# A change to a kernel

A Trainium2 kernel in raw Bass. Each change is traced through the code before it is run; then its result is given, and at the end why.

## The inputs

From the reference program:

~~~python
kernel_name = 'mk_decoder_postln_d2_seqx_r4_e1c7a7'
~~~

The reference program's inputs, by name, type and shape:

~~~text
x: float32 [8, 256, 256]
ctx_1024: float32 [8, 120, 256]
mask_BxSxS2_ik0: int32 [8, 256, 120]
L0_attn_W_Q: float32 [16, 64, 256]
L0_attn_W_K: float32 [16, 64, 256]
L0_attn_W_V: float32 [16, 64, 256]
L0_attn_W_O: float32 [16, 256, 64]
L0_xattn_W: float32 [256, 256]
L0_xattn_b: float32 [256]
L0_ffn_gate_w: float32 [256, 8]
L0_ffn_dense_1_w: float32 [8, 1024, 256]
L0_ffn_dense_1_b: float32 [8, 1024]
L0_ffn_dense_2_w: float32 [8, 256, 512]
L0_ffn_dense_2_b: float32 [8, 256]
L1_attn_Wq: float32 [256, 256]
L1_attn_Wk: float32 [256, 256]
L1_attn_Wv: float32 [256, 256]
L1_attn_gate_w: float32 [256, 256]
L1_attn_gate_b: float32 [256]
L1_attn_p_w: float32 [256, 256]
L1_attn_p_b: float32 [256]
L1_attn_out_w: float32 [256, 256]
L1_attn_out_b: float32 [256]
L1_attn_clock_w: float32 [256, 16]
L1_attn_clock_b: float32 [16]
L1_attn_ln1_g: float32 [256]
L1_attn_ln1_b: float32 [256]
L1_attn_ln2_g: float32 [256]
L1_attn_ln2_b: float32 [256]
L1_attn_mlp_w1: float32 [256, 1024]
L1_attn_mlp_b1: float32 [1024]
L1_attn_mlp_w2: float32 [1024, 256]
L1_attn_mlp_b2: float32 [256]
L1_xattn_Wq: float32 [256, 256]
L1_xattn_Wk: float32 [256, 256]
L1_xattn_Wv: float32 [256, 256]
L1_xattn_Wp: float32 [256, 256]
L1_xattn_bp: float32 [256]
L1_ffn_W_r: float32 [256, 256]
L1_ffn_W_k: float32 [256, 256]
L1_ffn_W_v: float32 [256, 256]
L1_ffn_mu_r: float32 [256]
L1_ffn_mu_k: float32 [256]
~~~

## The kernel

This version passes the check below. Parts that the changes do not touch are left out, as marked.

~~~python
import concourse.bass as bass
from concourse import mybir
from contextlib import ExitStack
import numpy as np
F32 = mybir.dt.float32
I32 = mybir.dt.int32
U32 = mybir.dt.uint32
ALU = mybir.AluOpType
ACT = mybir.ActivationFunctionType
AX = mybir.AxisListType
B, S, D = 8, 256, 256
S2 = 120
P = 128
KD = D // P
GB = 2
G = B // GB
GT = GB * S
NT = GT // P
TILES = B * S // P
# ... lines 20 to 23 left out
NE, FF = 8, 512
# ... lines 25 to 27 left out
SLOT_TILES = 2 * B * S // P + NE - 1
# ... lines 29 to 32 left out
HX, DHX = 4, 64
# ... lines 34 to 38 left out
        self.words = ctx.enter_context(nc.sbuf_tensor("words", [P, self.WORDS], F32))
        self.psum = ctx.enter_context(nc.psum_tensor("bank", [P, 8 * 512], F32))
        self.bank = [self.psum[:, i * 512:(i + 1) * 512] for i in range(8)]
# ... lines 42 to 45 left out
    def sem(self, name):
        s = self.free.pop() if self.free else self.ctx.enter_context(self.nc.semaphore(name))
        self.used.append(s)
        return s
# ... lines 50 to 61 left out
class Norm:
    def __init__(self, mem, name, y=None, product=True, turned=True):
        self.stats = mem.sem(f"{name}_stats")
        self.rstd = mem.sem(f"{name}_rstd")
# ... lines 66 to 69 left out
        if turned:
            self.turned = mem.sem(f"{name}_turned")
# ... lines 72 to 76 left out
        self.inv = mem.take([P, NT])
# ... lines 78 to 81 left out
    last = dve.bn_aggr(n.mv[:, t, :], n.bn[:, t, :])
    if t == NT - 1:
        last.then_inc(n.stats, 1)
def norm_rows(dve, g, n, out):
    dve.drain()
    dve.wait_ge(n.rstd, g + 1)
# ... lines 88 to 90 left out
def norm_rstd(pool, g, n, eps, minus_half):
# ... lines 92 to 95 left out
    pool.tensor_tensor(n.inv[:, :], n.var[:, :], minus_half, ALU.pow).then_inc(n.rstd, 1)
def norm_turn(pe, g, n, rows, banks, ident):
    for t in range(NT):
# ... lines 99 to 103 left out
        last.then_inc(n.turned, 1)
def norm_copy(act, g, n, banks, out):
    for t in range(NT):
        act.wait_ge(n.turned, NT * g + t + 1)
# ... lines 108 to 117 left out
def attention_layers(nc, dram, memory, keep):
    with ExitStack() as ctx:
        sb = memory.take
        bank = memory.bank
        sem = memory.sem
        w1, w2, b1, b2 = keep["experts"]
        ident = keep["ident"]
# ... lines 125 to 128 left out
        gate_w = sb([P, KD, NE])
# ... lines 130 to 136 left out
        negmax, rowsum, inv = (sb([P, SLOTS0, 2, 2]) for _ in range(3))
        memory.mark = max(memory.mark, keep["behind"])
        OH = 2 * NT
# ... lines 140 to 146 left out
        x1, x1t = sb([P, NT, D]), sb([P, KD, GT])
# ... lines 148 to 151 left out
        negx, sumx, invx = (sb([P, NT]) for _ in range(3))
        x2t = sb([P, KD, GT])
# ... lines 154 to 156 left out
        gd, ge, gq = (sb([P, NT]) for _ in range(3))
        lane, earlier, ones = sb([P, P]), sb([P, P]), sb([P, P])
        token, expert, number = sb([P, TILES]), sb([P, NT, NE]), sb([P, SLOT_TILES])
        both, running = sb([P, NT, NE]), sb([P, TILES + 1, NE])
        picked, high = sb([P, 2, NT, NE]), sb([P, 2, NT])
        code, low = sb([P, 2, TILES]), sb([P, 2, TILES])
        length, end, spare = sb([P, NE]), sb([P, NE]), sb([P, NE])
# ... lines 164 to 169 stand in the diff
        weights, xloaded, loaded, const, rowsout = (sem(f"a_{n}") for n in ("weights", "xloaded", "loaded", "const", "rowsout"))
        chunk, ev_act, ev_dve = sem("chunk"), sem("ev_act"), sem("ev_dve")
        scores, shifted, exped, probs = sem("scores"), sem("shifted"), sem("exped"), sem("probs")
# ... lines 173 to 175 left out
        gmm, gread, gdiff, gexp = sem("gmm"), sem("gread"), sem("gdiff"), sem("gexp")
        tables, chosen, counted, ranked = sem("tables"), sem("chosen"), sem("counted"), sem("ranked")
        hotlow, hothigh, lasthigh, placed, gathered, selected, sourced = (sem(n) for n in (
# ... lines 179 to 184 stand in the diff
        TURNS = UNITS // 2 + 3
        THIRDS = 3
        FINAL, HALF0 = G - 1, NT // GB
        HEADS, QUERIED, SUMMED, SCORED = (0, 2), (7, 5), (6, 4), (0, 2)
        TURNED1, TURNED2 = (6, 4), (7, 5)
        SCORES = ((0, 1), (6, 7))
        QK = 2 * PAIRS0
        FIRSTQ = 2 * P
        VC = NT * (E0 // 512)
# ... lines 194 to 201 stand in the diff
            return slice(t * P, (t + 1) * P)
        def weights_of(j):
# ... lines 204 to 216 left out
        def tiles_of(b):
            return range(HALF0 * b, HALF0 * b + HALF0)
        def both_of(n):
            return bank[n][:, :].rearrange("p (k n) -> p k n", k=KD)
        def hot(n):
            quarter = OH // 2
            if n < quarter:
                return firsthots[:, n, :, :]
            if n < 3 * quarter:
                return weighthots[:, n - quarter, :, :]
            if n < 4 * quarter:
                return tokenhots[:, n - 3 * quarter, :, :]
            if n < 6 * quarter:
                return latehots[:, n - 4 * quarter, :, :]
            return (firsthots if n < 7 * quarter else tokenhots)[:, n % quarter, :, :]
        def free_after(n):
            return n - 3 * OH + 1 if n < 3 * OH + OH // 2 else n - 2 * OH + 1
        def x2(g, t):
            return keep["x"][:, NT * g + t, :]
        @block.sync
        def _(sp):
# ... lines 238 to 254 left out
            for g in range(G):
                if g + 1 < G:
                    sp.wait_ge(chunk, NCH * g + NCH)
                    load_x(g + 1)
                else:
                    sp.wait_ge(zcopied, UNITS * G)
                    sp.dma_start(b1[:, :, :], dram["b1"].rearrange("p (e c) -> p e c", e=NE)).then_inc(keep["b1load"], 16)
                    for e in range(EARLY - 1):
                        load_expert(sp, dram, keep, e)
                for t in range(NT):
                    sp.wait_ge(n2.normed, NT * g + t + 1)
                    sp.dma_start(dram["x2"].rearrange("(i p) n -> i p n", p=P)[NT * g + t], x2(g, t)).then_inc(rowsout, 16)
                if g + 1 < G:
# ... lines 268 to 270 left out
                    sp.wait_ge(n2.product, NT * g + NT)
                    load_rest(g + 1)
            sp.wait_ge(placed, OH + OH // 2)
            load_expert(sp, dram, keep, EARLY - 1)
            sp.wait_ge(rowsout, 16 * NT * G)
        @block.gpsimd
        def _(pool):
# ... lines 278 to 299 left out
            pool.nop().then_inc(tables, 1)
            def one_hot(n, both_parts=True):
                r, t = n % 2, n // 2
                if n >= 3 * OH:
                    pool.wait_ge(placed, free_after(n))
                pool.tensor_scalar(hot(n)[:, 0, :], lane[:, :], low[:, r, t:t + 1], None, ALU.is_equal).then_inc(hotlow, 1)
                if both_parts:
                    pool.tensor_scalar(hot(n)[:, 1, :], lane[:, :], code[:, r, t:t + 1], token[:, t:t + 1],
                                       ALU.is_equal, ALU.mult).then_inc(hothigh, 1)
            def last_rstd(n, b):
# ... lines 310 to 313 left out
                pool.tensor_tensor(n.inv[:, h], n.var[:, h], minus_half[:, h], ALU.pow).then_inc(n.rstd, 1)
            for g in range(G):
                for j in range(UNITS):
# ... lines 317 to 322 left out
                    if g == FINAL - 1 and j % 4 == 0:
                        pool.wait_ge(ranked, 1)
                        one_hot(j // 4)
                    if g == FINAL and j % 2 == 0:
                        pool.wait_ge(ranked, 2)
                        one_hot(OH // 2 + j // 2)
                if g < FINAL:
                    norm_rstd(pool, g, n1, eps[:, :], minus_half[:, :])
                    norm_rstd(pool, g, n2, eps[:, :], minus_half[:, :])
            one_hot(OH + 4)
            last_rstd(n1, 0)
            for n in range(OH + 5, 2 * OH):
                one_hot(n)
            pool.wait_ge(ranked, G - 1)
            pool.wait_ge(heads, UNITS * G)
# ... lines 338 to 354 stand in the diff
        @block.tensor
        def _(pe):
            def project(g, c):
                if c == 0:
                    pe.wait_ge(xloaded, 16 * g + 16)
                if g == 0 and c in (0, PAIRS0, QK):
                    pe.wait_ge({0: qweights, PAIRS0: kweights, QK: vweights}[c], 16)
                if g == 0 and c == FIRSTQ // P:
                    pe.wait_ge(restqueries, 16)
                if HALF * g + c // 2 >= 1:
                    pe.wait_ge((ev_act, ev_dve)[c % 2], HALF * g + c // 2)
                for k in range(KD):
                    if c < QK:
                        w, r = (wq if c < PAIRS0 else wk)[:, k, tok(c % PAIRS0)], xt[:, k, :]
                    else:
                        t, h = (c - QK) // 2, (c - QK) % 2
                        w, r = xt[:, k, tok(t)], wv[:, k, h * 512:(h + 1) * 512]
                    last = pe.matmul(bank[c % 2][:, :], w, r, start=k == 0, stop=k == KD - 1)
                last.then_inc(chunk, 1)
# ... lines 374 to 403 left out
            def turn(g, n, rows, banks):
                for t in range(NT):
                    pe.wait_ge(n.normed, NT * g + t + 1)
                    if t >= 2:
                        pe.wait_ge(n.copied, NT * g + t - 1)
                    for k in range(KD):
# ... lines 410 to 415 stand in the diff
                        last = pe.matmul(bank[4 + c][:, :], wx[:, k, tok(c)], x1t[:, k, :], start=k == 0, stop=k == KD - 1)
                    last.then_inc(xmm, 1)
# ... lines 418 to 427 left out
            def tail_turn(g):
                for t in range(NT):
# ... lines 430 to 432 left out
                    pe.transpose(bank[2 + t % 2][0:S2, 0:P], probx[:, t, :], ident[:, :]).then_inc(xtp, 1)
            def tail_sums(g):
                for t in range(NT):
                    pe.wait_ge(xtc, NT * g + t + 1)
                    if t >= 2:
                        pe.wait_ge(n2.added, NT * g + t - 1)
                    pe.matmul(bank[4 + t % 2][:, 0:D], probxt[:, t, :], mem[:, t // 2, :],
                              start=True, stop=True).then_inc(n2.product, 1)
            def tail_gate(g):
                pe.wait_ge(xtc, NT * g + NT)
                for t in range(NT):
                    pe.wait_ge(n2.copied, NT * g + t + 1)
# ... lines 445 to 448 left out
            def count(g):
                pe.wait_ge(chosen, g + 1)
                if g == 0:
                    pe.wait_ge(tables, 1)
                pe.wait_ge(xtc, NT * g + NT)
                pe.matmul(bank[3][:, 0:NT * NE], earlier[:, :], both[:, :, :].rearrange("p t e -> p (t e)"), start=True, stop=False)
                pe.matmul(bank[3][:, 0:NT * NE], ones[:, :], running[:, NT * g:NT * (g + 1), :].rearrange("p t e -> p (t e)"),
                          start=False, stop=True).then_inc(counted, 1)
# ... lines 457 to 466 stand in the diff
                product = bank[HEADS[t // HALF0] + t % HALF0][:, 0:D]
                for m in range(first, end):
# ... lines 469 to 471 left out
            def last_turn(n, b, rows, out):
                for i, t in enumerate(tiles_of(b)):
                    pe.wait_ge(n.normed, NT * FINAL + t + 1)
                    for k in range(KD):
                        last = pe.transpose(bank[out][:, k * S + i * P:k * S + (i + 1) * P], rows(t)[:, tok(k)], ident[:, :])
                last.then_inc(n.turned, 1)
# ... lines 478 to 491 left out
            def last_weights(b):
                for i, t in enumerate(tiles_of(b)):
                    pe.wait_ge(xexp, NT * FINAL + t + 1)
                    last = pe.transpose(bank[HEADS[b] + 1][0:S2, tok(i)], probx[:, t, :], ident[:, :])
                last.then_inc(xtp, 1)
            def last_sums(b):
                pe.wait_ge(xtc, NT * FINAL + b + 1)
# ... lines 499 to 504 stand in the diff
                    for k in range(KD):
                        last = pe.matmul(bank[SCORED[b]][:, i * NE:(i + 1) * NE], x2t[:, k, tok(t)], gate_w[:, k, :],
                                         start=k == 0, stop=k == KD - 1)
                last.then_inc(gmm, 1)
            def last_count(b):
                first = NT * FINAL + HALF0 * b
                counts = bank[SUMMED[b]]
                pe.wait_ge(chosen, FINAL + b + 1)
                pe.matmul(counts[:, 0:HALF0 * NE], earlier[:, :], both[:, HALF0 * b:HALF0 * b + HALF0, :].rearrange("p t e -> p (t e)"),
                          start=True, stop=False)
                last = pe.matmul(counts[:, 0:HALF0 * NE], ones[:, :], running[:, first:first + HALF0, :].rearrange("p t e -> p (t e)"),
                                 start=False, stop=True)
                if b == GB - 1:
                    last = pe.matmul(counts[:, HALF0 * NE:HALF0 * NE + NE], ones[:, :], running[:, TILES, :], start=True, stop=True)
                last.then_inc(counted, 1)
# ... lines 520 to 525 left out
            for g in range(G):
                pe.wait_ge(ev_act, HALF * (g + 1))
                pe.wait_ge(ev_dve, HALF * (g + 1))
                if g >= 1:
                    pe.wait_ge(n2.copied, NT * g)
                    pe.wait_ge(n2.added, NT * g)
                    pe.wait_ge(gread, g)
                    pe.wait_ge(ranked, g)
                for p in range(TURNS):
                    for i in scored_in(p):
                        unit_scores(g, i)
                    for j in headed_in(p):
# ... lines 538 to 545 stand in the diff
                        last_output(0)
                    if g == FINAL and p == TURNS - 3:
                        last_output(1)
                    if g == FINAL and p == TURNS - 2:
                        pe.wait_ge(shifted, UNITS * G)
                        last_turn(n1, 0, lambda t: x1[:, t, :], TURNED1[0])
# ... lines 552 to 559 left out
                for t in range(NT):
                    if t >= 2:
                        pe.wait_ge(n1.added, NT * g + t - 1)
                    for m in range(PAIRS0):
# ... lines 564 to 571 stand in the diff
                    if c == LOGITS:
                        pe.wait_ge(n1.added, NT * g + NT)
                        tail_logits(g)
                    if c == TURNX:
                        tail_turn(g)
                    if c == SUMS:
                        tail_sums(g)
                    if c == TURN2:
                        pe.wait_ge(xshift, NT * g + NT)
                        turn(g, n2, lambda t: x2(g, t), (6, 7))
                    if c == GATE:
# ... lines 583 to 589 stand in the diff
            last_output(3, 0, 6)
            pe.wait_ge(zcopied, UNITS * G)
            last_output(2, 6, 8)
            last_output(3, 6, 8)
            pe.wait_ge(loaded, 16 * LOADS * G)
            last_logits(0)
            last_weights(0)
# ... lines 597 to 617 stand in the diff
        def target(c):
            if c < QK:
                return (qt if c < PAIRS0 else kt)[:, c % PAIRS0, :]
# ... lines 621 to 623 left out
        def _(act):
            def leave(g, c):
                act.wait_ge(chunk, NCH * g + c + 1)
                act.activation(target(c), bank[c % 2][:, :], ACT.Copy).then_inc(ev_act, 1)
            def exponentials(g, i):
                act.wait_ge(shifted, UNITS * g + i + 1)
                for n in range(2):
                    for t in range(2):
                        c = slice(t * P, t * P + P * (t + 1))
                        last = act.activation(weights_of(i)[:, n, c], weights_of(i)[:, n, c], ACT.Exp,
                                              bias=negmax[:, i % SLOTS0, n, t:t + 1], scale=-1.0,
                                              accum_out=rowsum[:, i % SLOTS0, n, t:t + 1])
                last.then_inc(exped, 1)
            def sums_copy(g, p):
                if headed_in(p):
# ... lines 639 to 641 left out
                    act.activation(zt[:, m:m + 2, b * S:(b + 1) * S], both_of(5), ACT.Copy).then_inc(zcopied, 2)
            def rows_copy(g, n, banks, out):
                for t in range(NT):
                    act.wait_ge(n.turned, NT * g + t + 1)
                    act.activation(out[:, :, tok(t)], bank[banks[t % 2]][:, 0:D].rearrange("p (k n) -> p k n", k=KD),
                                   ACT.Copy).then_inc(n.copied, 1)
            def last_rows(n, b, source, out):
                act.wait_ge(n.turned, NT * FINAL + b + 1)
                act.activation(out[:, :, batch(b)], both_of(source), ACT.Copy).then_inc(n.copied, 1)
            def last_queries(b):
                act.wait_ge(xmm, KD * FINAL + b + 1)
                act.activation(qx[:, 0, batch(b)], both_of(QUERIED[b])[:, 0, :], ACT.Identity, bias=bx[:, 0:1])
                act.activation(qx[:, 1, batch(b)], both_of(QUERIED[b])[:, 1, :], ACT.Identity, bias=bx[:, 1:2]).then_inc(lastqueries, 1)
            def last_exponentials(b):
                for t in tiles_of(b):
                    act.wait_ge(xshift, NT * FINAL + t + 1)
                    act.activation(probx[:, t, :], probx[:, t, :], ACT.Exp, bias=negx[:, t:t + 1], scale=-1.0,
                                   accum_out=sumx[:, t:t + 1]).then_inc(xexp, 1)
            def last_weights(b):
                act.wait_ge(xtp, NT * FINAL + b + 1)
# ... lines 662 to 670 stand in the diff
            for g in range(G):
                for p in range(TURNS):
                    for i in scored_in(p):
                        if i == 2 * p:
                            sums_copy(g, p)
# ... lines 676 to 690 stand in the diff
                        act.wait_ge(xmm, KD * g + 1)
                        act.activation(qx[:, 0, :], bank[4][:, :], ACT.Identity, bias=bx[:, 0:1]).then_inc(qxr, 1)
                    if c == LOGITS:
                        for t in range(NT):
                            act.wait_ge(xshift, NT * g + t + 1)
                            act.activation(probx[:, t, :], probx[:, t, :], ACT.Exp, bias=negx[:, t:t + 1], scale=-1.0,
# ... lines 697 to 703 left out
                    if c == GATE:
                        act.wait_ge(gdiff, g + 1)
                        act.activation(ge[:, :], gd[:, :], ACT.Exp).then_inc(gexp, 1)
                    if c < NCH and c % 2 == 0:
                        leave(g + 1, c)
            last_queries(0)
            last_exponentials(0)
# ... lines 711 to 722 stand in the diff
                dve.wait_ge(chunk, NCH * g + c + 1)
                dve.tensor_copy(target(c), bank[c % 2][:, :]).then_inc(ev_dve, 1)
            def masked_max(g, i):
# ... lines 726 to 728 left out
                for n in range(2):
                    for t in range(2):
                        c = slice(t * P, t * P + P * (t + 1))
                        last = dve.tensor_tensor_reduce(out=weights_of(i)[:, n, c], in0=bank[SCORES[i % 2][n]][:, c], in1=mask0[:, c],
                                                        scale=-DH0 ** -0.5, scalar=3e38, op0=ALU.add, op1=ALU.min,
# ... lines 734 to 740 left out
                    dve.tensor_copy(turning[:, 512 * k:512 * k + 512], bank[2 + k][:, :]).then_inc(tcopied, 1)
            def choose(g, b=None):
# ... lines 743 to 750 stand in the diff
                                      keep["at"][:, tiles, r:r + 1].to_broadcast([P, own.stop - own.start, NE]), ALU.is_equal)
                dve.drain()
                dve.tensor_tensor(both[:, own, :], keep["chosen"][:, 0, tiles, :], keep["chosen"][:, 1, tiles, :], ALU.add)
                for t in range(own.start, own.stop):
                    dve.drain()
                    last = dve.tensor_tensor(running[:, NT * g + t + 1, :], running[:, NT * g + t, :], both[:, t, :], ALU.add)
                last.then_inc(chosen, 1)
            def rank(g, b=None):
                own = slice(0, NT) if b is None else slice(HALF0 * b, HALF0 * b + HALF0)
                tiles, number = slice(NT * g + own.start, NT * g + own.stop), own.stop - own.start
                dve.wait_ge(counted, g + 1 + (b or 0))
                for r in range(2):
                    dve.tensor_tensor(picked[:, r, own, :], keep["chosen"][:, r, tiles, :],
                                      bank[3 if b is None else SUMMED[b]][:, 0:number * NE].rearrange("p (t e) -> p t e", t=number), ALU.mult)
                dve.drain()
                place, at = keep["rank"][:, :, tiles], keep["at"][:, tiles, :].rearrange("p t r -> p r t")
                dve.tensor_reduce(place, picked[:, :, own, :], AX.X, ALU.add)
# ... lines 768 to 776 stand in the diff
                dve.drain()
                dve.nop().then_inc(ranked, 1)
# ... lines 779 to 787 stand in the diff
                dve.drain()
                dve.tensor_tensor(keep["base"][:, :], end[:, :], length[:, :], ALU.subtract)
                dve.tensor_tensor(passed[:, :, :], number[:, :].unsqueeze(2).to_broadcast([P, SLOT_TILES, NE - 1]),
                                  end[:, 0:NE - 1].unsqueeze(1).to_broadcast([P, SLOT_TILES, NE - 1]), ALU.is_ge)
# ... lines 792 to 801 left out
                dve.tensor_scalar(passed[:, :, 0], column[:, :], index[:, 0:1], None, ALU.is_equal).then_inc(selected, 1)
# ... lines 803 to 815 left out
            def last_rows(n, b, out):
                dve.drain()
                dve.wait_ge(n.rstd, FINAL + b + 1)
                for t in tiles_of(b):
                    dve.tensor_scalar(out(t), n.y[:, t, :], n.mv[:, t, 0:1], n.inv[:, t:t + 1],
                                      ALU.subtract, ALU.mult).then_inc(n.normed, 1)
            def last_max(b):
                dve.drain()
                dve.wait_ge(lastlogits, b + 1)
                for i, t in enumerate(tiles_of(b)):
                    dve.tensor_tensor_reduce(out=probx[:, t, :], in0=bank[HEADS[b]][:, i * S2:(i + 1) * S2], in1=maskf[:, t, :],
                                             scale=-1.0, scalar=3e38, op0=ALU.add, op1=ALU.min, accum_out=negx[:, t:t + 1]).then_inc(xshift, 1)
            def last_sums(b):
                h = slice(HALF0 * b, HALF0 * b + HALF0)
                dve.wait_ge(xexp, NT * FINAL + HALF0 * b + HALF0)
                dve.reciprocal(invx[:, h], sumx[:, h])
# ... lines 832 to 838 stand in the diff
                dve.wait_ge(gmm, FINAL + b + 1)
                dve.tensor_copy(score8[:, h, :], bank[SCORED[b]][:, 0:HALF0 * NE].rearrange("p (t e) -> p t e", t=HALF0))
                dve.drain()
                for t in tiles_of(b):
                    dve.max(top8[:, t, :], score8[:, t, :])
                dve.drain()
                for t in tiles_of(b):
                    dve.max_index(at8[:, t, :], top8[:, t, :], score8[:, t, :])
                dve.tensor_tensor(gd[:, h], top8[:, h, 1], top8[:, h, 0], ALU.subtract).then_inc(gdiff, 1)
                dve.drain()
                dve.tensor_copy(keep["at"][:, NT * FINAL + HALF0 * b:NT * FINAL + HALF0 * b + HALF0, :], at8[:, h, 0:2])
            def last_shares(b):
                h, tiles = slice(HALF0 * b, HALF0 * b + HALF0), slice(NT * FINAL + HALF0 * b, NT * FINAL + HALF0 * b + HALF0)
                first, second = (keep["weight"][:, tiles, r] for r in range(2))
                dve.wait_ge(gexp, FINAL + b + 1)
# ... lines 854 to 858 left out
            dve.memset(x1[:, 0, :], 1.0).then_inc(filled, 1)
            dve.wait_ge(const, 1)
            for c in range(1, NCH, 2):
                leave(0, c)
            for g in range(G):
                dve.wait_ge(loaded, 16 * LOADS * (g + 1))
                dve.tensor_scalar(maskf[:, :, :], maski[:, :, :], -1.0, 1e9, ALU.add, ALU.mult).then_inc(masked, 1)
# ... lines 866 to 873 stand in the diff
                            dve.reciprocal(inv[:, (i - 2) % SLOTS0, :, :], rowsum[:, (i - 2) % SLOTS0, :, :]).then_inc(inverted, 1)
                        if 0 <= i < UNITS:
                            masked_max(g, i)
                    if g == FINAL and p in (TURNS - 3, TURNS - 2):
                        last_output(p - TURNS + 3)
                    if g == FINAL and p == TURNS - 2:
                        last_rows(n1, 0, lambda t: x1[:, t, :])
                if g == FINAL:
                    break
                for t in range(NT):
# ... lines 884 to 895 stand in the diff
                        dve.drain()
                        for t in range(NT):
                            dve.wait_ge(xlogit, NT * g + t + 1)
                            dve.tensor_tensor_reduce(out=probx[:, t, :], in0=bank[6 + t % 2][:, 0:S2], in1=maskf[:, t, :],
                                                     scale=-1.0, scalar=3e38, op0=ALU.add, op1=ALU.min, accum_out=negx[:, t:t + 1]).then_inc(xshift, 1)
                    if c == SUMS:
# ... lines 902 to 904 left out
                        for t in range(NT):
                            dve.wait_ge(n2.product, NT * g + t + 1)
                            dve.scalar_tensor_tensor(n2.y[:, t, :], bank[4 + t % 2][:, 0:D], invx[:, t:t + 1], x1[:, t, :],
                                                     ALU.mult, ALU.add).then_inc(n2.added, 1)
                            norm_tile_stats(dve, g, n2, t)
                        norm_rows(dve, g, n2, lambda t: x2(g, t))
                    if c == GATE:
                        dve.wait_ge(gmm, g + 1)
                        dve.tensor_copy(score8[:, :, :], bank[2][:, 0:NT * NE].rearrange("p (t e) -> p t e", t=NT)).then_inc(gread, 1)
# ... lines 914 to 919 left out
                        dve.tensor_tensor(gd[:, :], top8[:, :, 1], top8[:, :, 0], ALU.subtract).then_inc(gdiff, 1)
                        dve.drain()
                        dve.tensor_copy(keep["at"][:, NT * g:NT * (g + 1), :], at8[:, :, 0:2])
                    if c == CHOOSE:
                        choose(g)
                        first, second = (keep["weight"][:, NT * g:NT * (g + 1), r] for r in range(2))
                        dve.wait_ge(gexp, g + 1)
# ... lines 927 to 930 left out
                        dve.tensor_tensor(second, first, ge[:, :], ALU.mult)
                    if c == RANK:
                        rank(g)
                    if c < NCH and c % 2:
                        leave(g + 1, c)
            last_output(2)
            last_output(3)
# ... lines 938 to 958 stand in the diff
            dve.wait_ge(sourced, 1)
            dve.tensor_copy(keep["source"][:, :], bank[0][:, 0:SLOT_TILES]).then_inc(routed, 1)
            last_shares(0)
            last_shares(1)
def expert_layer(nc, dram, memory, keep):
    with ExitStack() as ctx:
        sb = memory.take
        bank = memory.bank
        sem = memory.sem
        alone = memory.alone
        w1, w2, b1, b2 = keep["experts"]
        bias = b1[:, :, :].rearrange("p e c -> p (e c)")
        ident, chosen, rank, base, owneri, source = (keep[n] for n in ("ident", "chosen", "rank", "base", "owner", "source"))
# ... lines 972 to 1006 left out
        def _(pool):
# ... lines 1008 to 1010 left out
            def copy_values(j):
# ... lines 1012 to 1015 left out
                elif j == ARRIVING:
                    pool.wait_ge(ready, NE)
# ... lines 1018 to 1083 left out
        def _(act):
# ... lines 1085 to 1087 left out
            def sigmoid(j):
                act.wait_ge(clipped, j + 1)
                act.activation(sig[:, :], gate[:, :], ACT.Sigmoid, scale=1.702).then_inc(gated, 1)
            def copy_weights(j):
# ... lines 1092 to 1095 left out
                elif j == ARRIVING:
                    act.wait_ge(ready, NE)
# ... lines 1098 to 1156 left out
def last_layers(nc, dram, memory, keep):
    with ExitStack() as ctx:
        sb = memory.take
        bank = memory.bank
        psum = memory.psum
        sem = memory.sem
# ... lines 1163 to 1170 left out
        ident = keep["ident"]
        minus_half, eps = keep["l_minus_half"], keep["l_eps"]
        powers = sb([P, 4, NT])
        ones, tiny = sb([P, S]), sb([P, 1])
# ... lines 1175 to 1181 left out
        HALF = NT // 2
        n3, n4 = Norm(memory, "n3", keep["x"], product=False, turned=False), Norm(memory, "n4", keep["x"], product=False)
        n3.inv, n4.inv = powers[:, 2, :], powers[:, 3, :]
# ... lines 1185 to 1201 left out
        x1 = sb([P, NT, D])
# ... lines 1203 to 1242 left out
        def tok(t):
            return slice(t * P, (t + 1) * P)
# ... lines 1245 to 1258 left out
        def tiles_of(b):
            return slice(0, NT) if b is None else slice(HALF * b, HALF * b + HALF)
# ... lines 1261 to 1318 left out
        def _(pool):
# ... lines 1320 to 1349 left out
            def add_rest(g):
                pool.tensor_tensor(keep["x"][:, bass.ts(g, NT), :], keep["x"][:, bass.ts(g, NT), :], x1[:, :, :], ALU.add).then_inc(biased1, 1)
            def rstd(g, n, b):
# ... lines 1353 to 1356 left out
                pool.tensor_tensor(n.inv[:, h], n.var[:, h], minus_half[:, 0, h], ALU.pow).then_inc(n.rstd, 1)
            def front_rstd(g, b=None):
                h = tiles_of(b)
                pool.wait_ge(n3.stats, front_count(g, b))
                pool.tensor_tensor(powers[:, 2:4, h], powers[:, 0:2, h], minus_half[:, 2:4, h], ALU.pow).then_inc(n3.rstd, 1)
# ... lines 1362 to 1366 left out
            add_rows(0, 0, lambda t: x1[:, t, :]).then_inc(biased0, 1)
# ... lines 1368 to 1380 left out
            for p in range(1, PERIODS):
                a, r, z = stages(p)
                if z is not None:
                    pool.wait_ge(n6.turned, 2 * z + 2)
# ... lines 1385 to 1431 left out
            def last_bias(b):
                pool.wait_ge(n6.turned, 2 * LAST + b + 1)
# ... lines 1434 to 1439 left out
            pool.wait_ge(n6.turned, 2 * OTHER + 2)
# ... lines 1441 to 1462 left out
        def _(pe):
# ... lines 1464 to 1467 left out
            def turn(g, n, b, rows, out):
# ... lines 1469 to 1473 left out
                last.then_inc(n.turned, 1)
# ... lines 1475 to 1811 left out
            def last_turn(n, b, out):
                turn(LAST, n, b, lambda t: x(LAST, t), out)
# ... lines 1814 to 1954 left out
        def _(act):
# ... lines 1956 to 1960 left out
            def affine_copy(g, n, b, src, dst, gain, bias):
                act.wait_ge(n.turned, 2 * g + b + 1)
                for k in range(KD):
                    last = act.activation(half(dst, b)[:, k, :, :], turned_rows(src)[:, k, :, :], ACT.Identity,
                                          bias=cols[:, bias, k:k + 1], scale=cols[:, gain, k:k + 1])
                last.then_inc(n.copied, 1)
            def rectified(g, i, positive, size):
                c = FORMS[i]
                bias = cols[:, (BP, BCLK, BGATE)[c // 2], c % 2:c % 2 + 1]
                act.wait_ge(fmm, forms_of(g) + i + 1)
                act.activation(positive[:, c % 2, :], bank[4 + i % 2][:, :], ACT.Relu, bias=bias)
                act.activation(size[:, c % 2, :], bank[4 + i % 2][:, :], ACT.Abs, bias=bias).then_inc(fmread, 1)
            def gelu(g, c):
                act.wait_ge(m1mm, MC * g + c + 1)
                source = FIRSTM1[c] if g == 0 else M1BANK[c % 4]
                act.activation(m1t[:, c, :], bank[source][:, :], ACT.Gelu, bias=bm1[:, c:c + 1]).then_inc(m1g, 1)
            def context_exp(g, b, banks=(6, 7), sm=sm):
                act.wait_ge(xshift, GB * g + b + 1)
                for i in range(HALF):
                    for h in range(HX):
                        n = 2 * i + h // 2
                        c = HX * (h % 2) + n
                        last = act.activation(sm[:, HALF * b + i, h * S2:(h + 1) * S2], bank[banks[h % 2]][:, n * S2:(n + 1) * S2], ACT.Exp,
                                              bias=xneg[:, b, c:c + 1], scale=DHX ** -0.5, accum_out=xsum[:, HALF * b + i, h:h + 1])
# ... lines 1985 to 1988 left out
            def front_rows(g, b=None):
                for t in range(NT)[tiles_of(b)]:
                    act.wait_ge(n3.rstd, front_count(g, t // HALF))
                    act.wait_ge(n3.normed, NT * g + t + 1)
                    act.activation(xn[:, t, :], x(g, t), ACT.Copy, scale=n4.inv[:, t:t + 1]).then_inc(n4.normed, 1)
# ... lines 1994 to 2000 left out
            def p_rows(g, i):
                c = FORMS[i]
                act.wait_ge(fmm, forms_of(g) + i + 1)
                act.activation(pexps[:, c, :], bank[4 + i % 2][:, :], ACT.Identity, bias=cols[:, BP, c:c + 1]).then_inc(fmread, 1)
# ... lines 2005 to 2019 left out
            def exponential(g, j):
# ... lines 2021 to 2023 left out
                act.activation(es[:, j % 4, :, :], pair(j % 2)[:, :, 0:CAUSAL], ACT.Exp, scale=DH1 ** -0.5).then_inc(s1e, 1)
# ... lines 2025 to 2032 left out
            def first_rectified(b, i, positive, size):
                c = FORMS[i]
                bias = cols[:, (BP, BCLK, BGATE)[c // 2], c % 2:c % 2 + 1]
                act.wait_ge(fmm, 6 * b + i + 1)
                act.activation(positive[:, c % 2, batch(b)], bank[4 + i % 2][:, 0:S], ACT.Relu, bias=bias)
                act.activation(size[:, c % 2, batch(b)], bank[4 + i % 2][:, 0:S], ACT.Abs, bias=bias).then_inc(fmread, 1)
            def first_p_rows(b, i):
                c = FORMS[i]
                act.wait_ge(fmm, 6 * b + i + 1)
                act.activation(pexps[:, c, batch(b)], bank[4 + i % 2][:, 0:S], ACT.Identity, bias=cols[:, BP, c:c + 1]).then_inc(fmread, 1)
            def first_forms(b):
# ... lines 2044 to 2051 left out
                act.activation(gabs[:, :, part], gabs[:, :, part], ACT.Ln, bias=ones[:, 0:1]).then_inc(lgate, 1)
# ... lines 2053 to 2056 left out
                act.activation(clog[:, :, part], cabs[:, :, part], ACT.Ln, bias=ones[:, 0:1]).then_inc(uready, 1)
# ... lines 2058 to 2068 left out
            def first_gate(b):
# ... lines 2070 to 2075 left out
                act.activation(gabs[:, :, part], gabs[:, :, part], ACT.Exp, scale=-1.0).then_inc(ginv, 1)
            def first_factors(b):
# ... lines 2078 to 2081 left out
                act.activation(qfac[:, :, part], qfac[:, :, part], ACT.Ln, bias=tiny[:, :]).then_inc(lsum, 1)
                act.drain()
                act.activation(rn[:, heads_of], rn[:, heads_of], ACT.Exp, scale=-0.5).then_inc(rnr, 1)
                act.wait_ge(qsum, b + 1)
                act.activation(qfac[:, :, part], qfac[:, :, part], ACT.Exp, scale=-1.0).then_inc(qfr, 1)
# ... lines 2087 to 2107 left out
            for p in range(1, PERIODS):
                a, r, z = stages(p)
                if z is not None:
                    for b in range(2):
                        act.wait_ge(n6.turned, 2 * z + b + 1)
# ... lines 2113 to 2234 left out
            def last_rows(b, source):
                act.wait_ge(n6.turned, 2 * LAST + b + 1)
                act.activation(half(x4t, b), turned_rows(bank[source]), ACT.Copy).then_inc(n6.copied, 1)
# ... lines 2238 to 2763 left out
        last = memory.mark
# ... lines 2765 to 2832 left out
def kernel(**inputs):
# ... lines 2834 to 2837 left out
    for name, a in laid_out({k: np.asarray(v) for k, v in inputs.items()}).items():
        a = np.ascontiguousarray(a)
        arrays[f"in_{name}"] = a
        dram[name] = nc.dram_tensor(f"in_{name}", a.shape, mybir.dt.from_np(a.dtype), kind="ExternalInput").ap()
    dram["x2"] = nc.dram_tensor("x2_rows", (B * S, D), F32, kind="Internal").ap()
    dram["y2"] = nc.dram_tensor("y2_slots", (SLOTS, D), F32, kind="Internal").ap()
    dram["kx"] = nc.dram_tensor("kx_rows", (G - 1, P, KD * GB * S2), F32, kind="Internal").ap()
    dram["vx"] = nc.dram_tensor("vx_rows", (G - 1, S2, GB * D), F32, kind="Internal").ap()
    dram["out"] = nc.dram_tensor("out_x", (B * S, D), F32, kind="ExternalOutput").ap()
# ... lines 2847 to 2849 left out
~~~

## The check

Each version is built for the chip and then run in the instruction-level simulator with its race detector on. The run must end, and the outputs must be finite and agree with the reference within bounds. A version can fail by a data race, a semaphore race, a deadlock, NaN or inf, wrong values, a read of memory that it has not written, or a refusal by the build. The simulator fills memory that was never written with NaN and refuses most reads of bytes that still belong to an earlier tile.

## Change 1, to the kernel above

~~~diff
--- before.py
+++ after.py
@@ -164,6 +164,7 @@
         passed = sb([P, SLOT_TILES, NE - 1])
         owner, column = sb([P, SLOT_TILES]), sb([P, SLOT_TILES])
         index, table = sb([P, 1]), sb([P, P])
+        untoken = sb([P, NT])
         ROUND = 1.5 * 2 ** 23
         REGION = B * S // P
         qweights, kweights, vweights = (sem(f"a_{n}weights") for n in "qkv")
@@ -179,6 +180,7 @@
             "hotlow", "hothigh", "lasthigh", "placed", "tabled", "selected", "sourced"))
         n1, n2 = Norm(memory, "n1"), Norm(memory, "n2")
         filled, restqueries, routed = sem("a_filled"), sem("a_restqueries"), sem("routed")
+        lastraw, averaged, centred = sem("a_lastraw"), sem("a_averaged"), sem("a_centred")
         lastturned, lastqueries, lastadded, lastlogits, lastsums = (sem(f"a_last{n}") for n in (
             "turned", "queries", "added", "logits", "sums"))
         UNITS = GB * PAIRS0
@@ -194,8 +196,7 @@
         NCH = QK + VC
         HALF = NCH // 2
         LOADS = 4
-        AHEAD = 2
-        TURN1, QUERIES, LOGITS, TURNX, SUMS, TURN2, GATE = 4, 5, 7, 10, 12, 15, 17
+        TURN1, QUERIES, LOGITS, TURNX, SUMS, TURN2, GATE = 3, 5, 7, 10, 12, 15, 17
         CHOOSE, COUNT, RANK = 19, 21, 23
         block = ctx.enter_context(nc.Block(no_gpsimd_drain=True))
         def tok(t):
@@ -338,17 +339,19 @@
             for n in range(2 * OH, 2 * OH + 5):
                 one_hot(n)
             last_rstd(n1, 1)
-            for n in range(2 * OH + 5, 3 * OH):
-                one_hot(n)
+            one_hot(2 * OH + 5)
+            one_hot(2 * OH + 6)
             last_rstd(n2, 0)
+            one_hot(2 * OH + 7)
             last_rstd(n2, 1)
             pool.wait_ge(ranked, G)
             for n in range(3 * OH, 3 * OH + OH // 2):
-                one_hot(n)
+                one_hot(n, both_parts=False)
             pool.wait_ge(ranked, G + 1)
             for n in range(3 * OH + OH // 2, 4 * OH):
                 one_hot(n, both_parts=False)
             pool.wait_ge(routed, 1)
+            pool.wait_ge(rowsout, 16 * NT * G)
             for j in range(2):
                 pool.indirect_dma_start(keep["e_rows"][:, j, :], None, dram["x2"][:, :],
                                         bass.IndirectOffsetOnAxis(ap=keep["source"][:, j:j + 1], axis=0)).then_inc(keep["gathered"][j], 16)
@@ -410,6 +413,7 @@
                         last = pe.transpose(bank[banks[t % 2]][:, tok(k)], rows(t)[:, tok(k)], ident[:, :])
                     last.then_inc(n.turned, 1)
             def tail_queries(g):
+                pe.wait_ge(centred, 1)
                 pe.wait_ge(n1.copied, NT * g + NT)
                 for c in range(KD):
                     for k in range(KD):
@@ -457,10 +461,10 @@
             def place(first, last):
                 for n in range(first, last):
                     pe.wait_ge(hotlow, n + 1)
-                    if n < 4 * OH - OH // 2:
+                    if n < 3 * OH:
                         pe.wait_ge(hothigh, n + 1)
                     else:
-                        pe.wait_ge(lasthigh, n - 4 * OH + OH // 2 + 1)
+                        pe.wait_ge(lasthigh, n - 3 * OH + 1)
                     pe.matmul(bank[1][:, 0:P], hot(n)[:, 1, :], hot(n)[:, 0, :],
                               start=n == 0, stop=n == 4 * OH - 1).then_inc(placed, 1)
             def last_output(t, first=0, end=PAIRS0):
@@ -499,6 +503,17 @@
                 for i, t in enumerate(tiles_of(b)):
                     last = pe.matmul(both_of(SUMMED[b])[:, i, :], probxt[:, t, :], mem[:, b, :], start=True, stop=True)
                 last.then_inc(lastsums, 1)
+            def raw_turn(b):
+                for i, t in enumerate(tiles_of(b)):
+                    pe.wait_ge(lastraw, t + 1)
+                    for k in range(KD):
+                        last = pe.transpose(bank[TURNED2[b]][:, k * S + i * P:k * S + (i + 1) * P], n2.y[:, t, tok(k)], ident[:, :])
+                last.then_inc(n2.turned, 1)
+            def gate_mean():
+                pe.wait_ge(tables, 1)
+                for k in range(KD):
+                    last = pe.matmul(bank[5][:, 0:NE], ones[:, :], gate_w[:, k, :], start=k == 0, stop=k == KD - 1)
+                last.then_inc(averaged, 1)
             def last_gate(b):
                 pe.wait_ge(n2.copied, NT * FINAL + b + 1)
                 for i, t in enumerate(tiles_of(b)):
@@ -538,8 +553,6 @@
                         unit_heads(g, j)
                     if turned_in(p):
                         units_turn(g, turned_in(p)[0])
-                    if g < FINAL and p in (TURNS - 3, TURNS - 2):
-                        project(g + 1, p - TURNS + 3)
                     if g == FINAL and p == TURNS - 4:
                         pe.wait_ge(zcopied, UNITS * g + PAIRS0)
                         pe.wait_ge(shifted, UNITS * g + UNITS - 1)
@@ -564,8 +577,10 @@
                         last = pe.matmul(bank[6 + t % 2][:, 0:D], zt[:, m, tok(t)], wo[:, m, :],
                                          start=m == 0, stop=m == PAIRS0 - 1)
                     last.then_inc(n1.product, 1)
-                for c in range(AHEAD, NCH + 1):
+                for c in range(NCH + 1):
                     if c == TURN1:
+                        if g == 0:
+                            gate_mean()
                         turn(g, n1, lambda t: x1[:, t, :], (2, 3))
                     if c == QUERIES:
                         tail_queries(g)
@@ -583,7 +598,7 @@
                         tail_gate(g)
                     if c == COUNT:
                         count(g)
-                    if AHEAD <= c < NCH:
+                    if c < NCH:
                         project(g + 1, c)
             last_queries(0)
             last_output(2, 4, 6)
@@ -597,21 +612,20 @@
             last_turn(n1, 1, lambda t: x1[:, t, :], TURNED1[1])
             last_sums(0)
             last_queries(1)
+            raw_turn(0)
             place(0, 3)
             last_logits(1)
-            place(3, OH)
+            last_gate(0)
             last_weights(1)
-            last_turn(n2, 0, lambda t: x2(FINAL, t), TURNED2[0])
+            place(3, 6)
             last_sums(1)
-            last_gate(0)
-            place(OH, 2 * OH)
-            last_turn(n2, 1, lambda t: x2(FINAL, t), TURNED2[1])
-            place(2 * OH, 2 * OH + 2)
+            last_count(0)
+            raw_turn(1)
+            place(6, 10)
             last_gate(1)
-            last_count(0)
-            place(2 * OH + 2, 2 * OH + 6)
+            place(10, 2 * OH + 2)
             last_count(1)
-            place(2 * OH + 6, 4 * OH)
+            place(2 * OH + 2, 4 * OH)
             pe.wait_ge(gathered, 1)
             pe.wait_ge(selected, 1)
             pe.matmul(bank[0][:, 0:SLOT_TILES], table[:, :], passed[:, :, 0], start=True, stop=True).then_inc(sourced, 1)
@@ -662,9 +676,23 @@
                 act.activation(probxt[:, HALF0 * b:HALF0 * b + HALF0, :],
                                bank[HEADS[b] + 1][0:S2, 0:HALF0 * P].rearrange("p (t n) -> p t n", t=HALF0), ACT.Copy).then_inc(xtc, 1)
             def last_gate(b):
-                h = slice(HALF0 * b, HALF0 * b + HALF0)
                 act.wait_ge(gdiff, FINAL + b + 1)
-                act.activation(ge[:, h], gd[:, h], ACT.Exp).then_inc(gexp, 1)
+                act.wait_ge(n2.rstd, FINAL + b + 1)
+                for t in tiles_of(b):
+                    last = act.activation(ge[:, t:t + 1], gd[:, t:t + 1], ACT.Exp, scale=n2.inv[:, t:t + 1])
+                last.then_inc(gexp, 1)
+            def last_hots(b):
+                hots = range(3 * OH + OH // 2 * b, 3 * OH + OH // 2 * (b + 1))
+                act.wait_ge(ranked, FINAL + b + 1)
+                for n in hots:
+                    r, t = n % 2, n // 2
+                    act.wait_ge(placed, free_after(n))
+                    act.activation(hot(n)[:, 1, :], lane[:, :], ACT.Abs, bias=code[:, r, t:t + 1], scale=-1.0)
+                act.drain()
+                for n in hots:
+                    t = n // 2
+                    act.activation(hot(n)[:, 1, :], hot(n)[:, 1, :], ACT.Relu, bias=token[:, t:t + 1],
+                                   scale=untoken[:, t - 3 * NT:t - 3 * NT + 1]).then_inc(lasthigh, 1)
             act.dma_start(xt[:, :, :], dram["xt"].rearrange("(k p) n -> p k n", p=P)[:, :, 0:GT]).then_inc(xloaded, 16)
             for c in range(0, NCH, 2):
                 leave(0, c)
@@ -676,15 +704,13 @@
                         exponentials(g, i)
                     if 2 * p >= UNITS:
                         sums_copy(g, p)
-                    if g < FINAL and p == TURNS - 3:
-                        leave(g + 1, 0)
                     if g == FINAL and p == TURNS - 2:
                         last_rows(n1, 0, TURNED1[0], x1t)
                 if g == FINAL:
                     break
                 if g == 0:
                     act.wait_ge(weights, 4 * 16)
-                for c in range(AHEAD, NCH + 1):
+                for c in range(NCH + 1):
                     if c == TURN1:
                         rows_copy(g, n1, (2, 3), x1t)
                     if c == QUERIES:
@@ -711,12 +737,14 @@
             last_weights(0)
             last_rows(n1, 1, TURNED1[1], x1t)
             last_queries(1)
+            last_rows(n2, 0, TURNED2[0], x2t)
             last_exponentials(1)
             last_weights(1)
-            last_rows(n2, 0, TURNED2[0], x2t)
             last_gate(0)
             last_rows(n2, 1, TURNED2[1], x2t)
+            last_hots(0)
             last_gate(1)
+            last_hots(1)
         @block.vector
         def _(dve):
             def leave(g, c):
@@ -743,8 +771,9 @@
                 own = slice(0, NT) if b is None else slice(HALF0 * b, HALF0 * b + HALF0)
                 tiles = slice(NT * g + own.start, NT * g + own.stop)
                 if g == 0:
-                    dve.wait_ge(tables, 1)
                     dve.memset(running[:, 0, :], 0.0)
+                if g == FINAL and b == 0:
+                    dve.tensor_scalar(untoken[:, :], token[:, 3 * NT:], -1.0, None, ALU.mult)
                 dve.drain()
                 for r in range(2):
                     dve.tensor_tensor(keep["chosen"][:, r, tiles, :], expert[:, own, :],
@@ -768,9 +797,7 @@
                 dve.drain()
                 dve.tensor_scalar(high[:, :, own], place, -(P - 1) / 2, 1 / P, ALU.add, ALU.mult)
                 dve.drain()
-                dve.tensor_scalar(high[:, :, own], high[:, :, own], ROUND, None, ALU.add)
-                dve.drain()
-                dve.tensor_scalar(high[:, :, own], high[:, :, own], -ROUND, None, ALU.add)
+                dve.tensor_scalar(high[:, :, own], high[:, :, own], ROUND, -ROUND, ALU.add, ALU.add)
                 dve.drain()
                 dve.scalar_tensor_tensor(low[:, :, tiles], high[:, :, own], -float(P), place, ALU.mult, ALU.add)
                 dve.scalar_tensor_tensor(code[:, :, tiles], at, float(REGION), high[:, :, own], ALU.mult, ALU.add)
@@ -779,9 +806,7 @@
             def columns():
                 dve.tensor_scalar(length[:, :], bank[SUMMED[1]][:, HALF0 * NE:HALF0 * NE + NE], (P - 1) / 2, 1 / P, ALU.add, ALU.mult)
                 dve.drain()
-                dve.tensor_scalar(length[:, :], length[:, :], ROUND, None, ALU.add)
-                dve.drain()
-                dve.tensor_scalar(length[:, :], length[:, :], -ROUND, None, ALU.add)
+                dve.tensor_scalar(length[:, :], length[:, :], ROUND, -ROUND, ALU.add, ALU.add)
                 dve.drain()
                 dve.tensor_tensor_scan(end[:, :], ones[:, 0:NE], length[:, :], 0.0, ALU.mult, ALU.add)
                 dve.tensor_scalar(spare[:, :], length[:, :], -1.0, float(REGION), ALU.mult, ALU.add)
@@ -832,7 +857,10 @@
                 dve.drain()
                 dve.wait_ge(lastsums, b + 1)
                 for i, t in enumerate(tiles_of(b)):
-                    dve.scalar_tensor_tensor(n2.y[:, t, :], both_of(SUMMED[b])[:, i, :], invx[:, t:t + 1], x1[:, t, :], ALU.mult, ALU.add)
+                    dve.scalar_tensor_tensor(n2.y[:, t, :], both_of(SUMMED[b])[:, i, :], invx[:, t:t + 1], x1[:, t, :],
+                                             ALU.mult, ALU.add).then_inc(lastraw, 1)
+            def last_rows_statistics(b):
+                for t in tiles_of(b):
                     last_statistics(n2, t)
             def last_gate(b):
                 h = slice(HALF0 * b, HALF0 * b + HALF0)
@@ -866,8 +894,6 @@
                 for p in range(TURNS):
                     if turned_in(p - 1):
                         turned_copies(g, turned_in(p - 1)[0])
-                    if g < FINAL and p == TURNS - 1:
-                        leave(g + 1, 1)
                     for i in (2 * p - 1, 2 * p):
                         if 0 <= i - 2 < UNITS:
                             dve.wait_ge(exped, UNITS * g + i - 1)
@@ -884,12 +910,17 @@
                     dve.wait_ge(n1.product, NT * g + t + 1)
                     dve.tensor_tensor(n1.y[:, t, :], bank[6 + t % 2][:, 0:D], xg[:, t, :], ALU.add).then_inc(n1.added, 1)
                     norm_tile_stats(dve, g, n1, t)
-                for c in range(AHEAD, NCH + 1):
+                for c in range(NCH + 1):
                     if c == TURN1 - 2:
                         norm_rows(dve, g, n1, lambda t: x1[:, t, :])
                     if c == QUERIES:
                         if g == 0:
                             dve.wait_ge(weights, 4 * 16)
+                            dve.wait_ge(tables, 1)
+                            dve.wait_ge(averaged, 1)
+                            for k in range(KD):
+                                last = dve.scalar_tensor_tensor(gate_w[:, k, :], bank[5][:, 0:NE], -1.0 / D, gate_w[:, k, :], ALU.mult, ALU.add)
+                            last.then_inc(centred, 1)
                         dve.wait_ge(xmm, KD * g + KD)
                         dve.tensor_scalar(qx[:, 1, :], bank[5][:, :], bx[:, 1:2], None, ALU.add).then_inc(qxr, 1)
                     if c == LOGITS:
@@ -938,21 +969,18 @@
             last_max(0)
             last_rows(n1, 1, lambda t: x1[:, t, :])
             last_sums(0)
+            last_rows_statistics(0)
             last_max(1)
+            last_gate(0)
+            choose(FINAL, 0)
             last_rows(n2, 0, lambda t: x2(FINAL, t))
             last_sums(1)
-            last_gate(0)
-            last_rows(n2, 1, lambda t: x2(FINAL, t))
-            choose(FINAL, 0)
+            rank(FINAL, 0)
+            last_rows_statistics(1)
             last_gate(1)
             choose(FINAL, 1)
-            rank(FINAL, 0)
+            last_rows(n2, 1, lambda t: x2(FINAL, t))
             rank(FINAL, 1)
-            for n in range(4 * OH - OH // 2, 4 * OH):
-                r, t = n % 2, n // 2
-                dve.wait_ge(placed, free_after(n))
-                dve.tensor_scalar(hot(n)[:, 1, :], lane[:, :], code[:, r, t:t + 1], token[:, t:t + 1],
-                                  ALU.is_equal, ALU.mult).then_inc(lasthigh, 1)
             columns()
             dve.wait_ge(placed, 4 * OH)
             dve.tensor_copy(table[:, :], bank[1][:, 0:P]).then_inc(gathered, 1)
~~~

### Trace

1. Hunks in order.
   - Adds `untoken` [P,4] (NT=4, TILES=16, OH=8, FINAL=3).
   - Adds semaphores `lastraw`, `averaged`, `centred`.
   - Drops `AHEAD`; TURN1 goes from 4 to 3.
   - Pool: moves `one_hot(21..23)` around `last_rstd`, makes hots 24..27 one-part, and waits `rowsout` before the gather.
   - PE: `centred` wait in `tail_queries`; `place` takes `lasthigh` from n=24; new `raw_turn` (banks 7, 5) and `gate_mean` (bank 5); projections 0 and 1 move into the c loop; new tail order.
   - ACT: `last_gate` scales by `n2.inv`; new `last_hots`; leave(g+1,0) moves; new tail order.
   - DVE: the `tables` wait moves to QUERIES; ROUND pairs are fused; centring of `gate_w`; statistics split from `last_sums`; `leave(g+1,1)` moves; new tail order; the last hots are removed.

2. Is centring the gate right? `gate_mean` sums `gate_w` over all partitions and both k through `ones`, so every partition of bank 5 holds the column sum over D=256. DVE forms `gate_w - sum/D`. For a normalised row, whose mean is zero, logits are unchanged. For a raw row y, y·(w−mean w) equals (y−mean y)·w, and the row's positive `n2.inv` keeps the order. `ACT.Exp, scale=n2.inv[:, t:t + 1]` restores the difference. The mathematics holds.

3. Does `gate_mean` read `gate_w` before its DMA lands? No weights wait is printed beside it. In g=0 it runs at c=3, after `project(1, 2)`, which waits `ev_act >= HALF*1 + 1`. That count needs ACT's leave(1,0), which now follows `act.wait_ge(weights, 4 * 16)`. The order is therefore transitive. `ones` is covered by `tables`.

4. Bank 5 hazards. ACT read `both_of(5)` in `sums_copy` before leave(1,0), so the same chain covers it. DVE reads bank 5 after `averaged`, and the PE rewrites it in `tail_queries` only after `centred`. The in-place `gate_w` write follows `averaged`, and later PE reads follow `centred`. The operand pair is one PSUM tensor and one SBUF tensor, which is legal.

5. Deadlock in the c loop? DVE: c=1 `norm_rows`, leave 1, leave 3, then at c=5 waits `averaged`. PE: projects 0, 1, 2, then `gate_mean` and turn at c=3, projects 3 and 4, then waits `centred`. ACT: leave 0, leave 2, `rows_copy` at c=3, leave 4. Each wait is met by earlier work on the other queues. Banks 0 and 1 are projected later than before, and c=0 comes after the output products into banks 6 and 7. The first turn into banks 2 and 3 waits `n1.normed`, which follows DVE's turned copies.

6. Tail, PE against the others.
   - `raw_turn(0)` waits `lastraw` 1 and 2 from DVE `last_sums(0)`. Its bank 7 was read by ACT `last_queries(0)`, before the earlier logits. `n2.turned` reaches 13, and ACT `last_rows(n2,0)` waits 13.
   - `last_logits(1)` comes before PE `last_gate(0)`, so `last_max(1)` can run. `last_gate(0)` waits `n2.copied` 13, and ACT issues that copy before `last_exponentials(1)`. Bank 0 was read by `last_max(0)`, implied by `xexp` in `last_weights(0)`.
   - `last_sums(1)` (bank 4) is ahead of `last_count(0)`, which waits `chosen` 4. DVE reaches `choose(FINAL,0)` after `last_max(1)` and `gmm` 4, both already supplied.
   - `raw_turn(1)` needs `lastraw` 4. DVE's `last_rows(n2,0)` before it needs pool `last_rstd(n2,0)`, which follows one_hot(22) without a slot wait.
   - `rank(FINAL,0)` waits `counted` 4, already issued before `raw_turn(1)`.
   - PE `last_gate(1)` needs `n2.copied` 14. ACT's preceding `last_gate(0)` needs `gdiff` 4 and `rstd` 4, both available.
   - `last_count(1)` needs `chosen` 5, from DVE after `gmm` 5.
   No cycle appears.

7. Bank reuse in the tail. Bank 1 holds `place` from n=0. `last_weights(0)` also uses it, but `last_sums(0)` waits the ACT copy (`xtc`) first. `last_weights(1)` uses bank 3. Bank 6 for `last_count(0)` was read by DVE before `chosen` 4, and bank 4 for `last_count(1)` before `chosen` 5. Bank 5 for `raw_turn(1)` was read by `last_queries(1)`, whose semaphore `last_logits(1)` needs. Bank 2 for `last_gate(1)` was read before `xexp` 16.

8. Hots 24..31. Is the ACT substitute exact? The first activation gives |code − lane|. The second gives Relu(token − token·d): token at d=0, and at most 0 for integer d≥1. `untoken` index t−12 runs 0..3, written in `choose(FINAL,0)` before `rank(FINAL,0)`'s drain and `ranked` 4. `act.drain()` separates the two passes.

9. Hot slots and counts. n=24..27 reuse firsthots 0..3 and wait placed 1..4; n=28..31 reuse tokenhots and wait placed 13..16. On PE these places precede what ACT blocks: `place(3,6)` and `place(10,18)`. `hothigh` ends at 24, `lasthigh` counts 1..8 from ACT alone, and `place` waits n−23. Pool writes only part 0, so the parts do not overlap.

10. Does `(x + ROUND) + -ROUND` in one instruction still round? The Trainium skill's VectorE page gives fp32 internal computation and puts op0 and op1 of a `tensor_scalar` on separate ALU slices. The intermediate is then fp32 and the rounding survives. This rests on the simulator doing likewise.

11. Removed waits. The `tables` wait of `choose(0)` is now earlier on DVE, at g=0 QUERIES. `last_statistics` formerly followed the y write directly, so its hidden body faced the same read-after-write. Pool's `rowsout` total is 16·4·4=256, the full count, so the gather follows all x2 stores. SP supplies these after `n2.normed` 16 with no dependence on pool's wait. `last_shares` still waits `gexp` 4 and 5.

12. Weighing. `untoken` costs 16 bytes per partition and there are three semaphores; the hidden totals cannot be formed. The riskiest new access is the `gate_w`/bank 5 traffic, closed by `project`'s `ev_act` wait together with `averaged` and `centred`. Fused rounding is the remaining numerical doubt. No fault follows from the printed lines, so a pass is expected.

Verdict before the run: it passes the check (chance of passing: 80 in 100).

### Result

The version passed the check. It also gave the right result on a Trainium2 chip.

## Why change 1 passed

A near version failed with a data race:

~~~text
RaceCondition: Single-core race (core 0)
WRITE(words) without proper synchronization with prior op READ(words) which is Activation instruction #413, but this WRITE is only synchronized with Activation instructions through #407.
Prior Instruction I-3282 : ACT Activation out=[dt.float32@words_set+33816:[[49152, 128], [1, 128]]] in=[dt.float32@words_set+33816:[[49152, 128], [1, 128]], dt.float32@words_set+46108:[[49152, 128], [1, 1]], dt.float32@words_set+46504:[[49152, 128], [1, 1]], 0] func=ActivationFunctionType.Relu  update:S[lasthigh]++1
[cut]
~~~

From that version to this one:

~~~diff
--- before.py
+++ after.py
@@ -165,5 +165,5 @@
         owner, column = sb([P, SLOT_TILES]), sb([P, SLOT_TILES])
         index, table = sb([P, 1]), sb([P, P])
-        untoken = spare[:, 0:NT]
+        untoken = sb([P, NT])
         ROUND = 1.5 * 2 ** 23
         REGION = B * S // P
~~~

The riskiest spot is the storage of `untoken`. ACT reads it in `last_hots` as the `scale=untoken[:, t - 3 * NT:t - 3 * NT + 1]` operand of the Relu, and DVE runs on into `columns()` without waiting for `lasthigh`. In `columns()` DVE writes `spare`: `dve.tensor_scalar(spare[:, :], length[:, :], -1.0, float(REGION), ALU.mult, ALU.add)`. The line `untoken = sb([P, NT])` gives the negated token numbers bytes of their own, so that write cannot reach them.

The near version had `untoken = spare[:, 0:NT]`. Its message names a `WRITE(words)` against a READ by an ACT Relu that updates `lasthigh`; the two [1, 1] inputs are the scale and bias pointers. The message does not print the writing instruction; likely it is the `spare` line. DVE's write was ordered only with ACT through #407, while the Relu was #413. After `rank(FINAL, 1)` DVE meets no ACT wait before that write; `dve.wait_ge(placed, 4 * OH)`, which needs all eight `lasthigh` increments, comes after `columns()`.

The rule is from the message and code: a buffer shared by two engines needs a wait that covers its last reader before the other engine rewrites it. The Trainium skill's overview agrees that engines synchronise only through semaphores.

The trace in hindsight. The forecast was right, but the deciding risk was not the one named. Step 12 calls "the `gate_w`/bank 5 traffic" the riskiest; the near run shows it was the bytes behind `untoken`. Step 8 checked who writes `untoken` and that its index runs 0 to 3, and step 12 counted its 16 bytes, but no step asked whether a later DVE write could reach them. The range n=24 to 31, eight `lasthigh` increments and the `rowsout` total of 256 recount correctly. Step 10 left a numerical doubt about the fused rounding; the simulator pass and the correct chip run settle that it, and the centred gate of step 2, give the right result here. Step 11 rested on a left-out body of `last_statistics`.

To carry over. When work moves to another engine and gets a new operand, check that its storage is its own, or that every later writer of those bytes waits for the moved reader.
